# A change to a kernel

A Trainium2 kernel in Tile for eight cores. Each change is traced through the code before it is run; then its result is given, and at the end why.

## The inputs

The reference program's inputs, by name, type and shape, before any split over the cores:

~~~text
x: bfloat16 [2708, 128]
adj: bfloat16 [2708, 2708]
L0_gnn_W: bfloat16 [128, 128]
L0_gnn_b: bfloat16 [128]
L1_gnn_W: bfloat16 [128, 128]
L1_gnn_a: bfloat16 [1, 256]
L2_gnn_weight: bfloat16 [128, 128]
L2_gnn_bias: bfloat16 [128]
L3_gnn_node_weight: bfloat16 [256, 128]
L3_gnn_node_bias: bfloat16 [128]
L3_gnn_edge_weight: bfloat16 [128, 128]
L3_gnn_edge_bias: bfloat16 [128]
~~~

## The kernel

This version passes the check below. Parts that the changes do not touch are left out, as marked.

~~~python
import numpy as np
import math
import concourse.bass as bass
import concourse.tile as tile
from concourse import mybir
from concourse.kernels.custom_comms.mesh import tile_mesh_allgather_device
from concourse.masks import make_identity
F32 = mybir.dt.float32
BF16 = mybir.dt.bfloat16
AF = mybir.ActivationFunctionType
OP = mybir.AluOpType
AX = mybir.AxisListType
N = 2708
D = 128
P = 113
R = 339
S = 2712
G = 24
KT = 22
MAGIC = 12582912.0
BIG = 3.0e38
QC = 768
GROUPS = [list(range(8))]
LN2 = math.log(2.0)
MAXN = 0.996
ATH_MAX = 0.5 * math.log((1 + MAXN) / (1 - MAXN))
def input_shard_spec():
    return {}
def kernel(tc, ins, outs):
    nc = tc.nc
    x, adj, out = ins["x"], ins["adj"], outs[0]
    pid = nc.partition_id()
    start = nc.s_assert_within(pid * R - (pid // 7) * 4, 0, 2369)
    pd = nc.dram_tensor("pd", [2816, 2 * R], BF16)
    at_dram = nc.dram_tensor("at_dram", [S, R], BF16)
    import contextlib
    with contextlib.ExitStack() as ctx:
        const = ctx.enter_context(tc.tile_pool(name="const", bufs=1))
        big = ctx.enter_context(tc.tile_pool(name="big", bufs=1))
        work = ctx.enter_context(tc.tile_pool(name="work", bufs=2))
        attp = ctx.enter_context(tc.tile_pool(name="attp", bufs=3))
        pgp = ctx.enter_context(tc.tile_pool(name="pgp", bufs=16))
        ps = ctx.enter_context(
            tc.tile_pool(name="ps", bufs=6, space=bass.MemoryType.PSUM)
        )
        psh = ctx.enter_context(
            tc.tile_pool(name="psh", bufs=1, space=bass.MemoryType.PSUM)
        )
        def psum(shape, dt=F32):
            return ps.tile(shape, dt, tag="a", name="pst")
        def T(shape, dt, name, pool=const, tag=None):
            return pool.tile(shape, dt, name=name, tag=tag or name)
        def tss(out_, in0, s1, op0, s2=None, op1=None, eng=None):
            eng = eng or nc.vector
            if op1 is None:
                eng.tensor_scalar(out_, in0, s1, None, op0)
            else:
                eng.tensor_scalar(out_, in0, s1, s2, op0, op1)
        E_ = mybir.EngineType
# ... lines 60 to 64 left out
        HC = N // 2
        arow = T([P, 3, N], BF16, "arow", big)
        adj_own = adj[bass.ds(start, R), :].rearrange("(p t) k -> p t k", t=3)
        for h in range(2):
            for t in range(3):
# ... lines 70 to 74 left out
        nc.gpsimd.dma_start(
            out=x_own[:], in_=x[bass.ds(start, R), :].rearrange("(p t) f -> p t f", t=3)
        )
        wcat = T([D, 130], BF16, "wcat")
# ... lines 79 to 90 left out
        )
        we = T([D, D], BF16, "we")
        nc.sync.dma_start(out=we[:], in_=ins["L3_gnn_edge_weight"][:, :])
        for q, nm in enumerate(["L2_gnn_bias", "L3_gnn_node_bias", "L3_gnn_edge_bias"]):
            nc.gpsimd.dma_start(
                out=rows[:, q + 1, :], in_=ins[nm][:].partition_broadcast(D)
            )
        b2col = T([D, 1], BF16, "b2col")
        nc.gpsimd.dma_start(out=b2col[:], in_=ins["L2_gnn_bias"][:].unsqueeze(1))
        dblk = T([P, 3, R], BF16, "dblk")
        nc.gpsimd.dma_start(
            out=dblk[:],
            in_=adj[bass.ds(start, R), bass.ds(start, R)].rearrange("(p t) k -> p t k", t=3),
        )
        gp = nc.gpsimd
        I32 = mybir.dt.int32
        kvi = T([P, 8, 3], I32, "kvi")
        gp.iota(kvi[:], pattern=[[P, 8], [8 * P, 3]], base=0, channel_multiplier=1)
        gri = T([P, 8, 3, 2], I32, "gri")
        gp.iota(gri[:, :, :, 0], pattern=[[0, 8], [0, 3]], base=0, channel_multiplier=1)
        gp.iota(gri[:, :, :, 1], pattern=[[1, 8], [8, 3]], base=0, channel_multiplier=0)
        msk = T([P, 3], I32, "msk")
        gp.memset(msk[:], -4096)
        mabs = T([P, 1], I32, "mabs")
        gp.memset(mabs[:], 0x7FFFFFFF)
        m127 = T([P, 3], I32, "m127")
        gp.memset(m127[:], 127)
        mhi = T([P, 3], I32, "mhi")
        gp.memset(mhi[:], 0x3F80)
        dupv = T([P, 8, 3], F32, "dupv")
        gp.memset(dupv[:], -BIG)
        gp.memset(dupv[0:2, 7, 0:1], BIG)
        gp.memset(dupv[0:1, 7, 1:3], BIG)
        ones = T([P, 2, P], BF16, "ones")
        gp.memset(ones[:, 0, :], 1.0)
        gp.memset(ones[:, 1, :], -0.5)
        i128h = T([P, KT], I32, "i128h")
        gp.iota(i128h[:], pattern=[[D, KT]], base=0, channel_multiplier=0)
        i128 = T([P, D], I32, "i128")
        gp.iota(i128[:], pattern=[[1, D]], base=0, channel_multiplier=0)
        tri1 = T([D, D], BF16, "tri1")
        tri2 = T([D, D], BF16, "tri2")
        gp.memset(tri1[:], 1.0)
        gp.memset(tri2[:], 1.0)
        gp.affine_select(
            out=tri1[:], in_=tri1[:], pattern=[[1, D]], compare_op=OP.is_gt,
            fill=0.0, base=0, channel_multiplier=-1,
        )
        gp.affine_select(
            out=tri2[:], in_=tri2[:], pattern=[[-1, D]], compare_op=OP.is_ge,
            fill=0.0, base=0, channel_multiplier=1,
        )
        tsci = T([D, 1], I32, "tsci")
        gp.iota(tsci[:], pattern=[[0, 1]], base=0, channel_multiplier=1)
        tsc = T([D, 1], F32, "tsc")
        gp.tensor_copy(tsc[:], tsci[:])
        gp.memset(tsc[64:D, :], BIG)
        gp.tensor_scalar(tsc[32:64, :], tsc[32:64, :], -1.0, 32.0, OP.mult, OP.add)
        gp.affine_select(
            out=tsc[:], in_=tsc[:], pattern=[[0, 1]], compare_op=OP.not_equal,
            fill=-1.0, base=-22, channel_multiplier=1,
        )
        wz = T([D, 512], BF16, "wz")
        gp.memset(wz[:], 0.0)
        eqz = T([D, KT * D], BF16, "eqz")
        zsel = T([P, 3, D], BF16, "zsel")
        gp.memset(zsel[:], 0.0)
        wrep64 = T([D, D], BF16, "wrep64")
        gp.memset(wrep64[:], 0.0)
        dmask = T([P, 3, R], BF16, "dmask")
        gp.memset(dmask[:], 0.0)
        gp.affine_select(
            out=dmask[:], in_=dmask[:], pattern=[[1, 3], [-1, R]],
            compare_op=OP.not_equal, fill=1.0, base=0, channel_multiplier=3,
        )
        nc.scalar.preload_act_table_set("natural_log_exp_and_others")
        cst = T([D, 8], F32, "cst")
        vals = [1e-5, 1.0, -18 * LN2, 18 * LN2]
        for q, v_ in enumerate(vals):
            nc.vector.memset(cst[:, q : q + 1], v_)
        def cc(q, p=P):
            return cst[0:p, q : q + 1]
        def act(o, i, f, bias=None, scale=None, accum=None):
            kw = {}
            if bias is not None:
                kw["bias"] = bias
            if scale is not None:
                kw["scale"] = scale
            if accum is not None:
                kw["accum_out"] = accum
            nc.scalar.activation(o, i, f, **kw)
        def tt(o, a, b, op):
            nc.vector.tensor_tensor(o, a, b, op)
        def stt(o, a, s, b, op0, op1, accum=None):
            nc.vector.scalar_tensor_tensor(o, a, s, b, op0, op1, accum_out=accum)
        def exch(pairs):
            with tc.collective(
                replica_groups=GROUPS, shared_outs=[d for d, _, _ in pairs],
                sems=len(pairs),
            ) as col:
                incs = [
                    col.remote_dma_broadcast_einops(d, s, remote_sem=col.sems[q], repeat=pat)
                    for q, (d, s, pat) in enumerate(pairs)
                ]
                for q, (d, s, pat) in enumerate(pairs):
                    col.wait_inc(col.sems[q], incs[q], acquire=[d])
        def gather3(dst, src):
            with tc.collective(
                replica_groups=GROUPS, shared_outs=[dst[:]], sems=3
            ) as col:
                incs = [
                    col.remote_dma_broadcast_einops(
                        dst[:, t], src[:, t, :], remote_sem=col.sems[t],
                        repeat="R p f -> S p R f",
                    )
                    for t in range(3)
                ]
                for t in range(3):
                    col.wait_inc(col.sems[t], incs[t], acquire=[dst[:, t]])
        def warm(n):
            pt = psum([D, 512])
            for _ in range(n):
                nc.tensor.matmul(pt[:], ident[:], wz[:], start=True, stop=True)
        junk = T([P, N], BF16, "junk", big)
        dpart = T([P, 3, 4], F32, "dpart")
        Q = HC // 2
        for h in range(2):
            for t in range(3):
                lo = h * HC
                nc.vector.tensor_reduce(
                    dpart[:, t, 2 * h : 2 * h + 1], arow[0:P, t, lo : lo + Q], AX.X, OP.add
                )
                act(
                    junk[:, 0:Q], arow[0:P, t, lo + Q : lo + HC], AF.Identity,
                    accum=dpart[:, t, 2 * h + 1 : 2 * h + 2],
                )
        deg = T([P, 3], F32, "deg")
        nc.vector.tensor_reduce(deg[:], dpart[:], AX.X, OP.add)
        tss(deg[:], deg[:], 1.0, OP.add)
        dg = T([P, 3], F32, "dg")
        tss(dg[:], deg[:], 1e-18, OP.max)
        act(dg[:], dg[:], AF.Ln)
        act(dg[:], dg[:], AF.Exp, scale=-0.5)
        d_own = T([P, 3], F32, "d_own")
        stt(d_own[:], deg[:], 0.0, dg[:], OP.is_gt, OP.mult)
        dxo = T([P, 3, D], BF16, "dxo")
        for t in range(3):
            tss(dxo[:, t, :], x_own[:, t, :], d_own[:, t : t + 1], OP.mult)
        dx_all = T([P, 3, 8, D], BF16, "dx_all", big, "sh1")
        gather3(dx_all, dxo)
        at = T([P, G, R], BF16, "at", big)
        def kcol(g):
            return min(R * (g % 8), N - R) + g // 8
        pairs = [(t * 8 + c, t * 8 + c + 1) for c in range(0, 8, 2) for t in range(3)]
        for n, (ga, gb) in enumerate(pairs):
            if n < 2:
                pt = psh.tile([P, 2, 3, 114], BF16, tag=("acc_s", "hacc")[n], name="pth")
            else:
                pt = psum([P, 2, 3, 114], BF16)
            for q, g in enumerate((ga, gb)):
                lo = kcol(g)
                for t in range(3):
                    nc.tensor.transpose(
# ... lines 254 to 275 left out
        def tanh_pos(o, u, tmp):
            act(tmp, u, AF.Exp, scale=-2.0)
            act(tmp, tmp, AF.Ln, bias=cc(1, D))
            act(tmp, tmp, AF.Exp, scale=-1.0)
            tss(o, tmp, 2.0, OP.mult, -1.0, OP.add)
# ... lines 281 to 283 left out
        def hyper_bias():
# ... lines 285 to 287 left out
            yield
            tss(sb[:, 1:2], sb[:, 0:1], 1e-30, OP.max)
            act(sb[:, 2:3], sb[:, 1:2], AF.Ln, scale=2.0**36)
            act(sb[:, 3:4], sb[:, 2:3], AF.Exp, scale=0.5, bias=cc(2, D))
# ... lines 292 to 296 left out
            tss(sb[:, 5:6], sb[:, 6:7], 2.0, OP.mult, -1.0, OP.add)
            tss(sb[:, 5:6], sb[:, 5:6], MAXN, OP.min)
            tt(sb[:, 5:6], sb[:, 5:6], sb[:, 4:5], OP.mult)
            tss(hbrow[:], rows[:, 1, :], sb[:, 5:6], OP.mult)
# ... lines 301 to 303 left out
            yield
            pt = psum([D, 1])
            nc.tensor.matmul(pt[:], w2[:], hbcol[:], start=True, stop=True)
            nc.vector.tensor_copy(w2cat[:, D : D + 1], pt[:])
            yield
        w0t = T([D, D], BF16, "w0t")
        pt = psum([D, D], BF16)
        nc.tensor.transpose(pt[:], w0[:], ident[:])
        nc.scalar.copy(w0t[:], pt[:])
        w2cat = T([D, 129], BF16, "w2cat")
        pt = psum([D, D], BF16)
        nc.tensor.transpose(pt[:], w2[:], ident[:])
        nc.scalar.copy(w2cat[:, 0:D], pt[:])
        absum = T([P, 3], F32, "absum")
        for t in range(2):
            act(junk[:], arow[0:P, t, :], AF.Abs, accum=absum[:, t : t + 1])
        junkw = T([D, D], F32, "junkw")
        wa = T([D, 2], F32, "wa")
        for q in range(2):
            tt(junkw[:], wcat[:, 0:D], abc[:, q * D : (q + 1) * D], OP.mult)
            nc.vector.tensor_reduce(wa[:, q : q + 1], junkw[:], AX.X, OP.add)
            nc.vector.tensor_copy(wcat[:, D + q : D + q + 1], wa[:, q : q + 1])
        warep1 = T([D, D], BF16, "warep1")
        nc.vector.tensor_copy(warep1[:], wcat[:, D + 1 : D + 2].to_broadcast([D, D]))
        nc.vector.tensor_copy(
            wrep64[:, 0:32], wcat[:, D : D + 1].to_broadcast([D, 32])
        )
        xb = T([P, 3, D], F32, "xb")
        for t in range(3):
            tt(xb[:, t, :], x_own[:, t, :], rows[0:P, 0, :], OP.add)
        grf = T([P, 24, 2], F32, "grf")
        nc.vector.tensor_copy(grf[:], gri[:].rearrange("p c t u -> p (c t) u"))
        nc.vector.memset(grf[0:2, 21, :], 0.0)
        nc.vector.memset(grf[0:1, 22:24, :], 0.0)
        kvio = T([P, 3], I32, "kvio")
        gro = T([P, 3, 4], F32, "gro")
        dupo = T([P, 3], F32, "dupo")
        nc.vector.tensor_copy(gro[:, :, 0:2], grf[:, bass.ds(pid * 3, 3), :])
        for o_, s_ in ((kvio, kvi), (dupo, dupv)):
            nc.vector.tensor_copy(
                o_[:], s_[:].rearrange("p c t -> p (c t)")[:, bass.ds(pid * 3, 3)]
            )
        identf = T([D, D], F32, "identf")
        nc.vector.tensor_copy(identf[:], ident[:])
        agg = psum([D, R])
        order = [g for pr in pairs for g in pr]
        for n, g in enumerate(order):
            if n == 1:
                for t in range(3):
                    nc.tensor.matmul(
                        agg[:, t * P : (t + 1) * P], dxo[:, t, :], ident[0:P, 0:P],
                        start=False, stop=False, skip_group_check=True,
                    )
            nc.tensor.matmul(
                agg[:], dx_all[:, g // 8, g % 8, :], at[:, g, :],
                start=(n == 0), stop=(n == G - 1),
            )
        st = T([D, R], BF16, "st")
        hp = [psum([P, D]) for _ in range(3)]
        y = T([P, 3, D], F32, "y")
        for t in range(3):
# ... lines 365 to 368 left out
        class LN:
            def __init__(self, name):
                self.s = T([P, 3, 6], F32, name + "s")
                self.mv = T([P, 3, 2], F32, name + "m")
                self.r = T([P, 3], F32, name + "r")
                self.xb = T([P, 3, D], BF16, name + "b")
            def bn(self, y, t):
                nc.vector.bn_stats(self.s[:, t, :], y[:, t, :])
            def aggr(self, t):
                nc.vector.bn_aggr(self.mv[:, t, :], self.s[:, t, :])
            def rstd(self, t):
                act(self.r[:, t : t + 1], self.mv[:, t, 1:2], AF.Ln, bias=cc(0))
                act(self.r[:, t : t + 1], self.r[:, t : t + 1], AF.Exp, scale=-0.5)
# ... lines 382 to 394 left out
            def norm(self, o, y, t):
                tss(
                    o[:, t, :], y[:, t, :], self.mv[:, t, 0:1], OP.subtract,
                    self.r[:, t : t + 1], OP.mult,
                )
        def transpose_rows(xo, name):
            o = T([D, 3, P], BF16, name)
            for t in range(3):
                pt = psum([D, P], BF16)
                nc.tensor.transpose(pt[:], xo[:, t, :], ident[0:P, 0:P])
                nc.vector.tensor_copy(o[:, t, :], pt[:])
            return o
        l1 = LN("ln1")
        l1.run(
            y,
            lambda t: stt(
                y[:, t, :], hp[t][:], d_own[:, t : t + 1], xb[:, t, :], OP.mult, OP.add
            ),
            l1.rstd,
        )
        for t in range(3):
            l1.norm(l1.xb, y, t)
        x1t3 = transpose_rows(l1.xb, "x1t3")
        x1t = x1t3[:].rearrange("p t i -> p (t i)")
        pt = psum([P, 3, 2])
        for t in range(3):
            nc.tensor.matmul(
                pt[:, t, :], x1t3[:, t, :], wcat[:, D : D + 2], start=True, stop=True
            )
        warm(3)
        act(junk[:], arow[0:P, 2, :], AF.Abs, accum=absum[:, 2:3])
        rcs = T([P, 3, 2], F32, "rcs")
        nc.vector.tensor_copy(rcs[:], pt[:])
        key = T([P, 3], F32, "key")
        tss(key[:], rcs[:, :, 1], 1e-30, OP.add)
        tt(key[:].bitcast(I32), key[:].bitcast(I32), msk[:], OP.bitwise_and)
        tt(key[:].bitcast(I32), key[:].bitcast(I32), kvio[:], OP.bitwise_or)
        pk = T([P, 6], F32, "pk")
        nc.vector.tensor_copy(pk[:, 3:6], rcs[:, :, 0])
        tt(pk[:, 0:3], key[:], dupo[:], OP.max)
        kc = T([P, 8, 6], F32, "kc")
        exch([(kc[:], pk[:], "R p f -> S p R f")])
        def bcast_rows(cols, name):
            pt = psum([P, R])
            for t in range(3):
                nc.tensor.matmul(
                    pt[:, t * P : (t + 1) * P], cols[:, t : t + 1].to_broadcast([P, P]),
                    identf[0:P, 0:P], start=True, stop=True,
                )
            return T([P, R], F32, name), pt
        keyrow, keyp = bcast_rows(pk[:, 0:3], "keyrow")
        crow, crowp = bcast_rows(pk[:, 3:6], "crow")
        warm(4)
        kbf = T([P, 3], BF16, "kbf")
        nc.vector.tensor_copy(kbf[:], key[:])
        x1s = T([D, 3, P], BF16, "x1s")
        nc.vector.tensor_copy(x1s[:], x1t3[:])
        nc.vector.tensor_copy(gro[:, :, 2], kbf[:])
        tt(gro[:, :, 3], key[:], kbf[:], OP.subtract)
        grb = T([P, 3, 4], BF16, "grb")
        nc.vector.tensor_copy(grb[:], gro[:])
        nc.vector.tensor_copy(keyrow[:], keyp[:])
        x1t_all = T([D, 3, 8, P], BF16, "x1t_all", big)
        gather3(x1t_all, x1s)
        NACT = ([g for g in range(G) if g % 8 in (1, 4, 6)], [3, 6, 8, 11])
        NPOOL = ([], [5, 9, 13])
        class Count:
            def __init__(self, kind, name):
                self.kind, self.name = kind, name
                self.cnt = psum([P, R])
                self.pre = {}
            def compare(self, g):
                c, t0 = g % 8, g // 8
                k_ = kc[:, c, t0 : t0 + 1]
                pool_ = g in NPOOL[self.kind]
                cmp_ = attp.tile(
                    [P, R], BF16, name="cmpp" if pool_ else "cmp", bufs=3 if pool_ else 8
                )
                eng = gp if pool_ else nc.vector
                if g in NACT[self.kind]:
                    if self.kind == 0:
                        act(cmp_[:], keyrow[:], AF.Sign, bias=k_, scale=-1.0)
                    else:
                        act(cmp_[:], crow[:], AF.Sign, bias=k_)
                elif self.kind == 0:
                    tss(cmp_[:], keyrow[:], k_, OP.is_gt, eng=eng)
                else:
                    tss(cmp_[:], crow[:], k_, OP.add, 0.0, OP.is_lt, eng=eng)
                self.pre[g] = cmp_
            def emit(self, g0, g1):
                for g in range(g0, g1):
                    if g not in self.pre:
                        self.compare(g)
                    nc.tensor.matmul(
                        self.cnt[:], ones[:, 1 if g in NACT[self.kind] else 0, :],
                        self.pre[g][:], start=(g == 0), stop=(g == G - 1),
                    )
            def magic(self):
                o = T([P, 3], F32, self.name)
                jk = attp.tile([P, 3, P], F32, name="jk", bufs=1)
                for t in range(3):
                    stt(
                        jk[:, t, :], self.cnt[:, t * P : (t + 1) * P], 1.0,
                        identf[0:P, 0:P], OP.mult, OP.mult, accum=o[:, t : t + 1],
                    )
                tss(o[:], o[:], 0.5 * P * len(NACT[self.kind]) - 0.25, OP.add, MAGIC, OP.add)
                return o
        v = T([P, G, D], BF16, "v", big)
        wx = T([D, G * P], BF16, "wx", big)
        xt_flat = x1t_all[:].rearrange("p t r f -> p (t r f)")
        def project(n):
            pt = psum([D, 452])
            nc.tensor.matmul(
                pt[:], wrep64[:], xt_flat[:, n * 452 : (n + 1) * 452], start=True, stop=True
            )
            act(wx[:, n * 452 : (n + 1) * 452], pt[:], AF.Exp, scale=-0.99)
            pt = psum([P, 4, D])
            for q in range(4):
                g = n * 4 + q
                nc.tensor.matmul(
                    pt[:, q, :], xt_flat[:, g * P : (g + 1) * P], wcat[:, 0:D],
                    start=True, stop=True,
                )
            nc.scalar.copy(v[:, n * 4 : n * 4 + 4, :], pt[:])
        rank = Count(0, "rank")
        rank.emit(0, G)
        nc.scalar.copy(crow[:], crowp[:])
        cpos = Count(1, "posc")
        for g in NPOOL[1]:
            cpos.compare(g)
        rk = rank.magic()
        rlo = T([P, 3], I32, "rlo")
        rhi = T([P, 3], I32, "rhi")
        tt(rlo[:], rk[:].bitcast(I32), m127[:], OP.bitwise_and)
        tt(rhi[:], rk[:].bitcast(I32), mhi[:], OP.bitwise_and)
        oc = T([P, 3, D], BF16, "oc")
        od = T([P, 3, 4, KT], BF16, "od")
        o22 = T([P, 3, KT], BF16, "o22")
        tt(
            oc[:], i128[:].unsqueeze(1).to_broadcast([P, 3, D]),
            rlo[:].unsqueeze(2).to_broadcast([P, 3, D]), OP.is_equal,
        )
        tt(
            o22[:], i128h[:].unsqueeze(1).to_broadcast([P, 3, KT]),
            rhi[:].unsqueeze(2).to_broadcast([P, 3, KT]), OP.is_equal,
        )
        for t in range(3):
            tt(
                od[:, t, :, :], o22[:, t, :].unsqueeze(1).to_broadcast([P, 4, KT]),
                grb[:, t, :].unsqueeze(2).to_broadcast([P, 4, KT]), OP.mult,
            )
        for t in range(3):
            nc.vector.memset(x1t_all[:, t, 7, 0 : 2 if t == 0 else 1], 0.0)
        for n in range(2):
            project(n)
        prs = psum([D, 4 * KT])
        for t in range(3):
            nc.tensor.matmul(
                prs[:], oc[:, t, :], od[:, t, :, :].rearrange("p u f -> p (u f)"),
                start=(t == 0), stop=(t == 2),
            )
        rs_own = T([D, 4 * KT], BF16, "rs_own")
        nc.vector.tensor_copy(rs_own[:], prs[:])
        rs_all = T([D, 8, 4 * KT], BF16, "rs_all")
        exch([(rs_all[:], rs_own[:], "R p f -> S p R f")])
        project(2)
        project(3)
        cpos.emit(0, 13)
        hs = T([P, 3], F32, "hs")
        act(hs[:], rcs[:, :, 1], AF.Exp)
        for t in range(3):
            tss(zsel[:, t, 22:23], absum[:, t : t + 1], 0.0, OP.is_equal)
        wp = T([P, 8, 3], F32, "wp")
        act(wp[:], kc[:, :, 3:6], AF.Exp, scale=-0.99)
        rsum = T([D, 4, KT], F32, "rsum")
        sidx = T([D, KT], mybir.dt.uint32, "sidx")
        for h in range(2):
            nc.vector.tensor_reduce(
                rsum[:, 2 * h : 2 * h + 2, :].rearrange("p u f -> p (u f)"),
                rs_all[:, :, 2 * h * KT : 2 * (h + 1) * KT].rearrange("p r f -> p f r"),
                AX.X, OP.add,
            )
            if h == 0:
                stt(sidx[:], rsum[:, 1, :], float(P), rsum[:, 0, :], OP.mult, OP.add)
        rsrt = T([D, KT], F32, "rsrt")
        tt(rsrt[:], rsum[:, 2, :], rsum[:, 3, :], OP.add)
        er = T([D, KT], F32, "er")
        eq = T([D, KT], F32, "eq")
        act(er[:], rsrt[:], AF.Exp)
        act(eq[:], rsrt[:], AF.Exp, scale=0.01)
        ats = T([D, KT, R], BF16, "ats", big, "negm")
        def gather1(T_):
            kp = D if T_ < KT - 1 else 20
            gp.indirect_dma_start(
                ats[0:kp, T_, :], None, at_dram[:, :],
                bass.IndirectOffsetOnAxis(ap=sidx[0:kp, T_ : T_ + 1], axis=0),
            )
        for T_ in range(8):
            gather1(T_)
        def kp_of(T_):
            return D if T_ < KT - 1 else 20
        us = {}
        def stage_u(T_):
            kp = kp_of(T_)
            u1 = attp.tile([D, D], BF16, name="u1", bufs=6)
            u2 = attp.tile([D, D], BF16, name="u2", bufs=6)
            tss(u1[0:kp, :], tri1[0:kp, :], eq[0:kp, T_ : T_ + 1], OP.mult)
            act(u2[0:kp, :], tri2[0:kp, :], AF.Copy, scale=er[0:kp, T_ : T_ + 1])
            us[T_] = (u1, u2)
        nc.vector.tensor_copy(eqz[:, 0 : KT * D : D + 1], eq[:])
        nc.vector.tensor_copy(eqz[:, 32 : KT * D : D + 1], er[:])
        for T_ in range(4):
            stage_u(T_)
        cpos.emit(13, G)
        posc = cpos.magic()
        tss(posc[:], posc[:], -MAGIC, OP.add)
        pos_all = T([P, 8, 3], F32, "pos_all")
        exch([(pos_all[:], posc[:], "R p f -> S p R f")])
        for T_ in range(8, KT):
            gather1(T_)
        ybc = T([P, R], BF16, "ybc")
        posu = T([P, 8, 3], mybir.dt.uint32, "posu")
        tj = T([P, 8, 3], F32, "tj")
        tjb = T([P, 2, G], BF16, "tjb")
        coef = T([D, G * P], BF16, "coef", big)
        def positions():
            nc.vector.tensor_copy(posu[:], pos_all[:])
            tss(tj[:], pos_all[:], -63.5, OP.add, 1.0 / D, OP.mult)
            tss(tj[:], tj[:], MAGIC, OP.add, -MAGIC, OP.add)
            tjf = tj[:].rearrange("p c t -> p (c t)")
            nc.vector.tensor_copy(tjb[:, 0, :], tjf)
            tss(tjb[:, 1, :], tjf, -1.0, OP.mult)
            for h in range(2):
                nc.vector.tensor_copy(
                    tjr[:, h, :, :], tjb[:, h, :].unsqueeze(1).to_broadcast([P, 32, G])
                )
        def coefs(n):
            pt = psum([D, 4, P])
            for q in range(4):
                g = 4 * n + q
                nc.tensor.matmul(
                    pt[:, q, :],
                    tjr[:].rearrange("p h m g -> p (h m) g")[:, :, g % 8 * 3 + g // 8],
                    ident[0:P, 0:P], start=True, stop=True,
                )
            sl = slice(n * 452, (n + 1) * 452)
            stt(
                coef[:, sl], pt[:].rearrange("p q i -> p (q i)"), tsc[:, 0:1], wx[:, sl],
                OP.is_gt, OP.mult,
            )
        acc_s = psh.tile([D, R], F32, name="acc_s")
        def stage_b(T_):
            kp = kp_of(T_)
            m = D if T_ < KT - 1 else 32
            a_ = ats[0:kp, T_, :]
            p1, p2 = psum([D, R]), psum([D, R])
            nc.tensor.matmul(p1[0:m, :], us[T_][0][0:kp, 0:m], a_, start=True, stop=True)
            nc.tensor.matmul(p2[0:m, :], us[T_][1][0:kp, 0:m], a_, start=True, stop=True)
# ... lines 653 to 656 left out
            pb = attp.tile([D, 2 * R], BF16, name="pb", bufs=6)
# ... lines 658 to 662 left out
        def scale_ident(g):
            act(
                dwt[:, g, :], ident[0:P, 0:P], AF.Copy,
                scale=wp[:, g % 8, g // 8 : g // 8 + 1],
            )
        def denominator(g):
            tss(
                dns[:, g, :], ybc[:], wp[:, g % 8, g // 8 : g // 8 + 1], OP.mult,
                1.0, OP.max,
            )
        for g in range(12):
            scale_ident(g)
        for T_ in range(KT):
            stage_b(T_)
            if T_ + 4 < KT:
                stage_u(T_ + 4)
            if T_ in (1, 3):
                project(4 + T_ // 2)
            if T_ >= 10:
                scale_ident(T_ + 2)
            if T_ == 4:
                pt = psum([P, R])
                nc.tensor.matmul(pt[:], warep1[:, 0:P], x1t, start=True, stop=True)
                act(ybc[:], pt[:], AF.Exp, scale=-0.99)
            if T_ == 5:
                positions()
            if 6 <= T_ < KT - 1:
                denominator(T_ - 6)
        for t in range(3):
            nc.tensor.matmul(
                acc_s[:, t * P : (t + 1) * P], zsel[:, t, :], ident[0:P, 0:P],
                start=False, stop=(t == 2), skip_group_check=True,
            )
        sco = T([D, R], BF16, "sco")
        nc.vector.tensor_copy(sco[:], acc_s[:])
        hb = hyper_bias()
        next(hb)
        coefs(0)
        next(hb)
        for n in range(1, 6):
            coefs(n)
        next(hb)
        for g in range(KT - 7, G):
            denominator(g)
        pgs = []
        for g in range(G):
            pg = pgp.tile([P, 2 * R], BF16, name="pg")
            nc.gpsimd.indirect_dma_start(
                pg[:], None, pd[:, :],
                bass.IndirectOffsetOnAxis(ap=posu[:, g % 8, g // 8 : g // 8 + 1], axis=0),
            )
            pgs.append(pg)
        hacc = psh.tile([P, 3, D], F32, name="hacc")
        def accumulate(att, g):
            for t in range(3):
                nc.tensor.matmul(
                    hacc[:, t, :], att[:, t * P : (t + 1) * P], v[:, g, :],
                    start=(g == 0 and t == 0), stop=(g == G - 1), skip_group_check=True,
                )
        def warm_s(n, w=R):
            for _ in range(n):
                nc.tensor.matmul(
                    acc_s[:, 0:w], ident[:], wz[:, 0:w], start=True, stop=True,
                    skip_group_check=True,
                )
        st_ = {}
        warm_s(12)
        def f_num(g):
            c, t0 = g % 8, g // 8
            w_ = wp[:, c, t0 : t0 + 1]
            num = psum([P, R])
            nc.tensor.matmul(
                num[:], coef[:, g * P : (g + 1) * P], sco[:], start=True, stop=False
# ... lines 736 to 743 left out
        def f_sq(g):
            e = st_[g]
            e["sq"] = attp.tile([P, R], F32, name="sq")
            if g % 2:
                tt(
                    e["sq"][:].bitcast(I32), e["num"][:].bitcast(I32),
                    mabs[:].to_broadcast([P, R]), OP.bitwise_and,
                )
            else:
                act(e["sq"][:], e["num"][:], AF.Square)
            e["nd"] = attp.tile([P, R], BF16, name="nd", bufs=6)
            tt(e["nd"][:], e["num"][:], dns[:, g, :], OP.mult)
        def f_ln(g):
            e = st_[g]
            e["ln"] = attp.tile([P, R], F32, name="lsq")
            act(e["ln"][:], e["sq"][:], AF.Ln)
        def f_exp(g):
            e = st_[g]
            e["rec"] = attp.tile([P, R], BF16, name="rec")
            act(e["rec"][:], e["ln"][:], AF.Exp, scale=-2.0 if g % 2 else -1.0)
        def f_att(g):
            e = st_[g]
            att = attp.tile([P, R], BF16, name="att")
            tt(att[:], e["nd"][:], e["rec"][:], OP.mult)
            accumulate(att, g)
            if g < G - 5:
                warm_s(1, 256)
            elif g < G - 2:
                warm_s(1)
        for n in range(G + 6):
            for lag, stage in ((0, f_num), (2, f_sq), (3, f_ln), (4, f_exp), (6, f_att)):
                if 0 <= n - lag < G:
                    stage(n - lag)
        stt(hs[:], absum[:], 0.0, hs[:], OP.is_gt, OP.mult)
        next(hb)
        h1 = T([P, 3, D], BF16, "h1")
# ... lines 780 to 788 left out
        for g in range(0, G, 6):
            tss(posm[:, g : g + 6, :], at[:, g : g + 6, :], 0.0, OP.is_gt)
        def aggregate(op_all):
            f = op_all[:].rearrange("p t r f -> p (t r) f")
            o = [psum([P, D]) for _ in range(3)]
            for s_ in range(3):
                if s_ < 2:
# ... lines 796 to 810 left out
        def center(t):
            tss(l2.xb[:, t, :], yb[:, t, :], mv2[:, t, 0:1], OP.subtract)
        l2.run(yb, lambda t: tt(yb[:, t, :], hh[t][:], x1f[:, t, :], OP.add), center)
        q_ = {}
        def sc(nm, n=3):
            if nm not in q_:
                q_[nm] = T([P, n], F32, "q_" + nm)
            return q_[nm][:]
        tss(sc("v128"), mv2[:, :, 1], 128.0, OP.mult, 1e-19, OP.max)
        act(sc("lve"), mv2[:, :, 1], AF.Ln, bias=cc(0))
        act(sc("lv"), sc("v128"), AF.Ln)
        x2t = transpose_rows(l2.xb, "x2t")
        mx = [psum([P, 129]) for _ in range(3)]
        for t in range(3):
            nc.tensor.matmul(mx[t][:], x2t[:, t, :], w2cat[:], start=True, stop=True)
        tt(sc("lx2"), sc("lv"), sc("lve"), OP.subtract)
        act(sc("xn"), sc("lx2"), AF.Exp, scale=0.5)
        jq = T([P, 3, D], F32, "jq", tag="xb")
        sc("ssm")
        for t in range(3):
            act(jq[:, t, :], mx[t][:, 0:D], AF.Square, accum=sc("ssm")[:, t : t + 1])
        tss(sc("xc"), sc("xn"), 1.0 - 1e-7, OP.min)
        act(sc("l1"), sc("xc"), AF.Ln, bias=cc(1))
        act(sc("l2"), sc("xc"), AF.Ln, scale=-1.0, bias=cc(1))
        sc("p")
        for t in range(3):
            nc.vector.tensor_copy(sc("p")[:, t : t + 1], mx[t][:, D : D + 1])
        tss(sc("smc"), sc("ssm"), 1e-19, OP.max)
        tt(sc("ath"), sc("l1"), sc("l2"), OP.subtract)
        act(sc("lm"), sc("smc"), AF.Ln)
        tt(sc("ld"), sc("lm"), sc("lv"), OP.subtract)
        act(sc("ratio"), sc("ld"), AF.Exp, scale=0.5)
        tt(sc("u2"), sc("ath"), sc("ratio"), OP.mult)
        act(sc("imn"), sc("lm"), AF.Exp, scale=-0.5)
        act(sc("a"), sc("u2"), AF.Exp, scale=-1.0)
        act(l2.r[:], sc("lve"), AF.Exp, scale=-0.5)
        stt(sc("pim"), sc("p"), 2.0, sc("imn"), OP.mult, OP.mult)
        def tanh_of(a, o):
            tss(sc("da"), a, 1.0, OP.add)
            tss(sc("na"), a, -1.0, OP.mult, 1.0, OP.add)
            nc.vector.reciprocal(sc("rd"), sc("da"))
            tt(o, sc("na"), sc("rd"), OP.mult)
        tanh_of(sc("a"), sc("th"))
        tss(sc("m"), sc("th"), MAXN, OP.min)
        stt(sc("xy2"), sc("th"), MAXN, sc("pim"), OP.min, OP.mult)
        stt(sc("mi"), sc("th"), MAXN, sc("imn"), OP.min, OP.mult)
        tt(sc("m2"), sc("m"), sc("m"), OP.mult)
        tss(sc("sy"), sc("xy2"), y2[0:P, :], OP.add)
        tss(sc("c1"), sc("xy2"), 1.0, OP.add)
        tt(sc("S"), sc("m2"), sc("sy"), OP.add)
        stt(sc("dn"), sc("m2"), y2[0:P, :], sc("c1"), OP.mult, OP.add)
        sd = sc("sd", 6)
        tss(sd[:, 0:3], sc("S"), 1e-30, OP.max)
        tss(sd[:, 3:6], sc("dn"), 1e-15, OP.max)
        act(sc("L", 6), sd, AF.Ln, scale=2.0**36)
        tss(sc("A"), sc("xy2"), y2p1[0:P, :], OP.add)
        tss(sc("B"), sc("m2"), -1.0, OP.mult, 1.0, OP.add)
        tt(sc("ami"), sc("A"), sc("mi"), OP.mult)
        tt(sc("ldn"), sc("L")[:, 0:3], sc("L")[:, 3:6], OP.subtract)
        tt(sc("ls"), sc("L")[:, 0:3], sc("L")[:, 3:6], OP.add)
        act(sc("n"), sc("ldn"), AF.Exp, scale=0.5)
        act(sc("isq"), sc("ls"), AF.Exp, scale=-0.5)
        tss(sc("n1"), sc("n"), MAXN, OP.min, 1.0, OP.add)
        tss(sc("n2"), sc("n"), MAXN, OP.min, -1.0, OP.add)
        act(sc("l1"), sc("n1"), AF.Ln)
        act(sc("l2"), sc("n2"), AF.Ln, scale=-1.0)
        tt(sc("bb"), sc("B"), sc("isq"), OP.mult)
        tt(sc("aal"), sc("ami"), sc("isq"), OP.mult)
        tt(sc("f"), sc("l1"), sc("l2"), OP.subtract)
        stt(sc("FB"), sc("f"), 2.0**35, sc("bb"), OP.mult, OP.mult)
        stt(sc("FA"), sc("f"), 2.0**35, sc("aal"), OP.mult, OP.mult)
        xt = T([P, 3, D], BF16, "xt")
        for t in (1, 2):
            act(jq[:, t, :], hbrow[0:P, :], AF.Identity, scale=sc("FB")[:, t : t + 1])
        tss(jq[:, 0, :], hbrow[0:P, :], sc("FB")[:, 0:1], OP.mult)
        for t in range(3):
            stt(
                xt[:, t, :], mx[t][:, 0:D], sc("FA")[:, t : t + 1], jq[:, t, :],
                OP.mult, OP.add,
# ... lines 890 to 904 left out
        for t in range(3):
            tss(rs[:, t, :], sp[t][:], 0.0, OP.max)
            act(jq[:, t, :], sp[t][:], AF.Square, accum=ss[:, t : t + 1])
            stt(
                jr[:, t, :], rs[:, t, :], 1.0, rs[:, t, :], OP.mult, OP.mult,
                accum=ss[:, 3 + t : 4 + t],
            )
        ls = T([P, 6], F32, "ls")
        tss(ss[:], ss[:], 1e-30, OP.max)
        act(ls[:], ss[:], AF.Ln, scale=2.0**36)
        tss(sc("x0"), ls[:, 0:3], -0.5, OP.mult, math.log(ATH_MAX) + 18 * LN2, OP.add)
        tss(sc("h1"), ls[:, 3:6], 0.5, OP.mult, -18 * LN2, OP.add)
        stt(sc("lun"), sc("x0"), 0.0, sc("h1"), OP.min, OP.add)
        act(sc("irs"), ls[:, 3:6], AF.Exp, scale=-0.5)
        act(sc("un"), sc("lun"), AF.Exp)
        act(sc("a"), sc("un"), AF.Exp, scale=-2.0)
        tss(sc("irs"), sc("irs"), 2.0**18, OP.mult)
        tanh_of(sc("a"), sc("th"))
        stt(sc("de"), sc("th"), MAXN, sc("irs"), OP.min, OP.mult)
        yc = T([P, 3, D], F32, "yc")
        l3 = LN("ln3")
        l3.run(
            yc,
            lambda t: stt(
                yc[:, t, :], rs[:, t, :], sc("de")[:, t : t + 1], x2f[:, t, :],
                OP.mult, OP.add,
# ... lines 931 to 939 left out
        tt(jd[:], dblk[:], dmask[:], OP.mult)
        nc.vector.tensor_reduce(diag[:], jd[:], AX.X, OP.add)
        base = T([P, 3, D], F32, "base", tag="x1f")
        x3f = T([P, 3, D], F32, "x3f")
        for t in range(3):
            l3.norm(x3f, yc, t)
        tss(x3f[:], x3f[:], 2.0, OP.mult)
        for t in range(3):
            stt(
                base[:, t, :], nbeb[0:P, :], diag[:, t : t + 1], x3f[:, t, :],
                OP.mult, OP.add,
            )
        x3v = x3_all[:].rearrange("p t r f -> p (t r) f")
        warm_s(34)
        sides = []
        for q, m in enumerate((at, posm, negm)):
            pt = psum([D, R])
            for g in range(G):
                nc.tensor.matmul(
# ... lines 959 to 971 left out
        ws = [we[:], wn[:, 0, :], wn[:, 1, :]]
        o3 = [psum([P, D]) for _ in range(3)]
        for q in range(3):
            for t in range(3):
# ... lines 976 to 981 left out
        l4.run(
            yd, lambda t: tt(yd[:, t, :], o3[t][:], base[:, t, :], OP.add), l4.rstd
        )
        for t in range(3):
            l4.norm(l4.xb, yd, t)
        o_all = T([P, 8, 3, D], BF16, "o_all", big, "sh1")
        halves = ((0, 64), (64, P))
        with tc.collective(
            replica_groups=GROUPS, shared_outs=[o_all[:]], sems=2
        ) as col:
            incs = [
# ... lines 993 to 995 left out
                )
                for q, (a, b) in enumerate(halves)
            ]
            for q, (a, b) in enumerate(halves):
                col.wait_inc(col.sems[q], incs[q], acquire=[o_all[a:b]])
        for a, b in halves:
# ... lines 1002 to 1004 left out
            )
            a2 = max(a, 2)
            nc.scalar.dma_start(
                out=out[2369 + 3 * a2 : 2369 + 3 * b, :].rearrange("(p t) f -> p t f", t=3),
# ... lines 1009 to 1015 left out
~~~

## The check

Each version is built for the chip and then run in the instruction-level simulator with its race detector on. The run must end, and the outputs must be finite and agree with the reference within bounds. A version can fail by a data race, a semaphore race, a deadlock, NaN or inf, wrong values, a read of memory that it has not written, or a refusal by the build. The simulator fills memory that was never written with NaN and refuses most reads of bytes that still belong to an earlier tile. Tile gives a tile its slot at its first write; tiles of one tag take their slots in the order in which the code first writes them, while other ready work may be reordered; a deadlock over slots is found when the kernel is built. The race detector takes semaphore waits and drains, with what follows from them, as order. Queue order serves between TensorE's matmuls and transposes, except in the row-tile case below; on another engine it does not order a compute instruction's write after an earlier compute instruction's read, whatever the distance. It also counts as data races, when nothing orders them, two engines on one PSUM bank and 32-partition quadrant, reads included; two matmuls from different row tiles of one tiling mode into one bank and quadrant; and two Pool instructions in which different Q7 cores both read or both write the same 16 partitions, the cores being counted from each operand's start partition. A wait on an engine's compute instruction covers its earlier compute instructions. Most reads of SBUF or PSUM bytes last written under another tensor's name are refused, padding included.

## Change 1, to the kernel above

~~~diff
--- before.py
+++ after.py
@@ -106,9 +106,6 @@
         I32 = mybir.dt.int32
         kvi = T([P, 8, 3], I32, "kvi")
         gp.iota(kvi[:], pattern=[[P, 8], [8 * P, 3]], base=0, channel_multiplier=1)
-        gri = T([P, 8, 3, 2], I32, "gri")
-        gp.iota(gri[:, :, :, 0], pattern=[[0, 8], [0, 3]], base=0, channel_multiplier=1)
-        gp.iota(gri[:, :, :, 1], pattern=[[1, 8], [8, 3]], base=0, channel_multiplier=0)
         msk = T([P, 3], I32, "msk")
         gp.memset(msk[:], -4096)
         mabs = T([P, 1], I32, "mabs")
@@ -226,13 +223,12 @@
                 )
         deg = T([P, 3], F32, "deg")
         nc.vector.tensor_reduce(deg[:], dpart[:], AX.X, OP.add)
-        tss(deg[:], deg[:], 1.0, OP.add)
         dg = T([P, 3], F32, "dg")
-        tss(dg[:], deg[:], 1e-18, OP.max)
+        tss(dg[:], deg[:], 1.0, OP.add, 1e-18, OP.max)
         act(dg[:], dg[:], AF.Ln)
         act(dg[:], dg[:], AF.Exp, scale=-0.5)
         d_own = T([P, 3], F32, "d_own")
-        stt(d_own[:], deg[:], 0.0, dg[:], OP.is_gt, OP.mult)
+        stt(d_own[:], deg[:], -1.0, dg[:], OP.is_gt, OP.mult)
         dxo = T([P, 3, D], BF16, "dxo")
         for t in range(3):
             tss(dxo[:, t, :], x_own[:, t, :], d_own[:, t : t + 1], OP.mult)
@@ -331,18 +327,14 @@
         xb = T([P, 3, D], F32, "xb")
         for t in range(3):
             tt(xb[:, t, :], x_own[:, t, :], rows[0:P, 0, :], OP.add)
-        grf = T([P, 24, 2], F32, "grf")
-        nc.vector.tensor_copy(grf[:], gri[:].rearrange("p c t u -> p (c t) u"))
-        nc.vector.memset(grf[0:2, 21, :], 0.0)
-        nc.vector.memset(grf[0:1, 22:24, :], 0.0)
         kvio = T([P, 3], I32, "kvio")
-        gro = T([P, 3, 4], F32, "gro")
+        gro = T([P, 3, 2], F32, "gro")
         dupo = T([P, 3], F32, "dupo")
-        nc.vector.tensor_copy(gro[:, :, 0:2], grf[:, bass.ds(pid * 3, 3), :])
         for o_, s_ in ((kvio, kvi), (dupo, dupv)):
             nc.vector.tensor_copy(
                 o_[:], s_[:].rearrange("p c t -> p (c t)")[:, bass.ds(pid * 3, 3)]
             )
+        nc.vector.tensor_copy(gro[:, :, 0], kvio[:])
         identf = T([D, D], F32, "identf")
         nc.vector.tensor_copy(identf[:], ident[:])
         agg = psum([D, R])
@@ -424,13 +416,13 @@
         warm(3)
         act(junk[:], arow[0:P, 2, :], AF.Abs, accum=absum[:, 2:3])
         rcs = T([P, 3, 2], F32, "rcs")
+        key = T([P, 3], F32, "key")
+        pk = T([P, 6], F32, "pk")
+        tss(key[:], pt[:, :, 1], 1e-30, OP.add)
         nc.vector.tensor_copy(rcs[:], pt[:])
-        key = T([P, 3], F32, "key")
-        tss(key[:], rcs[:, :, 1], 1e-30, OP.add)
         tt(key[:].bitcast(I32), key[:].bitcast(I32), msk[:], OP.bitwise_and)
+        nc.vector.tensor_copy(pk[:, 3:6], rcs[:, :, 0])
         tt(key[:].bitcast(I32), key[:].bitcast(I32), kvio[:], OP.bitwise_or)
-        pk = T([P, 6], F32, "pk")
-        nc.vector.tensor_copy(pk[:, 3:6], rcs[:, :, 0])
         tt(pk[:, 0:3], key[:], dupo[:], OP.max)
         kc = T([P, 8, 6], F32, "kc")
         exch([(kc[:], pk[:], "R p f -> S p R f")])
@@ -445,18 +437,13 @@
         keyrow, keyp = bcast_rows(pk[:, 0:3], "keyrow")
         crow, crowp = bcast_rows(pk[:, 3:6], "crow")
         warm(4)
-        kbf = T([P, 3], BF16, "kbf")
-        nc.vector.tensor_copy(kbf[:], key[:])
         x1s = T([D, 3, P], BF16, "x1s")
         nc.vector.tensor_copy(x1s[:], x1t3[:])
-        nc.vector.tensor_copy(gro[:, :, 2], kbf[:])
-        tt(gro[:, :, 3], key[:], kbf[:], OP.subtract)
-        grb = T([P, 3, 4], BF16, "grb")
-        nc.vector.tensor_copy(grb[:], gro[:])
+        nc.vector.tensor_copy(gro[:, :, 1], key[:])
         nc.vector.tensor_copy(keyrow[:], keyp[:])
         x1t_all = T([D, 3, 8, P], BF16, "x1t_all", big)
         gather3(x1t_all, x1s)
-        NACT = ([g for g in range(G) if g % 8 in (1, 4, 6)], [3, 6, 8, 11])
+        NACT = ([g for g in range(G) if g % 8 in (1, 4, 6)], [3, 6, 8, 11, 16])
         NPOOL = ([], [5, 9, 13])
         class Count:
             def __init__(self, kind, name):
@@ -527,9 +514,9 @@
         rhi = T([P, 3], I32, "rhi")
         tt(rlo[:], rk[:].bitcast(I32), m127[:], OP.bitwise_and)
         tt(rhi[:], rk[:].bitcast(I32), mhi[:], OP.bitwise_and)
-        oc = T([P, 3, D], BF16, "oc")
-        od = T([P, 3, 4, KT], BF16, "od")
-        o22 = T([P, 3, KT], BF16, "o22")
+        oc = T([P, 3, D], F32, "oc")
+        od = T([P, 3, 2, KT], F32, "od")
+        o22 = T([P, 3, KT], F32, "o22")
         tt(
             oc[:], i128[:].unsqueeze(1).to_broadcast([P, 3, D]),
             rlo[:].unsqueeze(2).to_broadcast([P, 3, D]), OP.is_equal,
@@ -540,44 +527,36 @@
         )
         for t in range(3):
             tt(
-                od[:, t, :, :], o22[:, t, :].unsqueeze(1).to_broadcast([P, 4, KT]),
-                grb[:, t, :].unsqueeze(2).to_broadcast([P, 4, KT]), OP.mult,
+                od[:, t, :, :], o22[:, t, :].unsqueeze(1).to_broadcast([P, 2, KT]),
+                gro[:, t, :].unsqueeze(2).to_broadcast([P, 2, KT]), OP.mult,
             )
         for t in range(3):
             nc.vector.memset(x1t_all[:, t, 7, 0 : 2 if t == 0 else 1], 0.0)
-        for n in range(2):
-            project(n)
-        prs = psum([D, 4 * KT])
+        project(0)
+        prs = psum([D, 2 * KT])
         for t in range(3):
             nc.tensor.matmul(
                 prs[:], oc[:, t, :], od[:, t, :, :].rearrange("p u f -> p (u f)"),
                 start=(t == 0), stop=(t == 2),
             )
-        rs_own = T([D, 4 * KT], BF16, "rs_own")
+        rs_own = T([D, 2 * KT], F32, "rs_own")
         nc.vector.tensor_copy(rs_own[:], prs[:])
-        rs_all = T([D, 8, 4 * KT], BF16, "rs_all")
+        rs_all = T([D, 8, 2 * KT], F32, "rs_all")
         exch([(rs_all[:], rs_own[:], "R p f -> S p R f")])
+        cpos.emit(0, 9)
+        project(1)
         project(2)
-        project(3)
-        cpos.emit(0, 13)
         hs = T([P, 3], F32, "hs")
         act(hs[:], rcs[:, :, 1], AF.Exp)
-        for t in range(3):
-            tss(zsel[:, t, 22:23], absum[:, t : t + 1], 0.0, OP.is_equal)
         wp = T([P, 8, 3], F32, "wp")
         act(wp[:], kc[:, :, 3:6], AF.Exp, scale=-0.99)
-        rsum = T([D, 4, KT], F32, "rsum")
         sidx = T([D, KT], mybir.dt.uint32, "sidx")
-        for h in range(2):
+        rsrt = T([D, KT], F32, "rsrt")
+        for h, o_ in enumerate((sidx, rsrt)):
             nc.vector.tensor_reduce(
-                rsum[:, 2 * h : 2 * h + 2, :].rearrange("p u f -> p (u f)"),
-                rs_all[:, :, 2 * h * KT : 2 * (h + 1) * KT].rearrange("p r f -> p f r"),
+                o_[:], rs_all[:, :, h * KT : (h + 1) * KT].rearrange("p r f -> p f r"),
                 AX.X, OP.add,
             )
-            if h == 0:
-                stt(sidx[:], rsum[:, 1, :], float(P), rsum[:, 0, :], OP.mult, OP.add)
-        rsrt = T([D, KT], F32, "rsrt")
-        tt(rsrt[:], rsum[:, 2, :], rsum[:, 3, :], OP.add)
         er = T([D, KT], F32, "er")
         eq = T([D, KT], F32, "eq")
         act(er[:], rsrt[:], AF.Exp)
@@ -605,7 +584,10 @@
         nc.vector.tensor_copy(eqz[:, 32 : KT * D : D + 1], er[:])
         for T_ in range(4):
             stage_u(T_)
-        cpos.emit(13, G)
+        for t in range(3):
+            tss(zsel[:, t, 22:23], absum[:, t : t + 1], 0.0, OP.is_equal)
+        cpos.emit(9, G)
+        project(3)
         posc = cpos.magic()
         tss(posc[:], posc[:], -MAGIC, OP.add)
         pos_all = T([P, 8, 3], F32, "pos_all")
@@ -686,8 +668,9 @@
                 act(ybc[:], pt[:], AF.Exp, scale=-0.99)
             if T_ == 5:
                 positions()
-            if 6 <= T_ < KT - 1:
-                denominator(T_ - 6)
+            if 6 <= T_ < KT - 2:
+                for g in range(min(2 * (T_ - 6), T_ + 2), min(2 * (T_ - 5), T_ + 3)):
+                    denominator(g)
         for t in range(3):
             nc.tensor.matmul(
                 acc_s[:, t * P : (t + 1) * P], zsel[:, t, :], ident[0:P, 0:P],
@@ -702,7 +685,7 @@
         for n in range(1, 6):
             coefs(n)
         next(hb)
-        for g in range(KT - 7, G):
+        for g in range(22, G):
             denominator(g)
         pgs = []
         for g in range(G):
~~~

### Trace

1. The hunks, in order.
 - (a) `gri` and its two iotas go.
 - (b) `deg` loses its in-place `+1`. `dg` fuses add and max, and `d_own` compares with -1.
 - (c) `grf` and its zeroing memsets go. `gro` shrinks to [P,3,2], column 0 taken from `kvio`.
 - (d) `key` reads `pt[:, :, 1]` from PSUM directly, and the `pk` writes are reordered.
 - (e) `kbf` and `grb` go. `gro[:, :, 1]` is `key`, and `NACT[1]` gains 16.
 - (f) `oc`, `od`, `o22`, `rs_own` and `rs_all` become F32, and `prs` is [D,44].
 - (g) `project(0..3)` and `cpos.emit` are re-interleaved, with the split at 9.
 - (h) `rsum` goes. Two reductions write `sidx` (uint32) and `rsrt`.
 - (i) The `zsel` column writes move later.
 - (j) `denominator` runs on a new schedule.

2. Hunk (b). Before, `deg` held s+1 and the mask was s+1 > 0. Now `deg` holds s and the mask is s > -1, the same condition. `dg` is max(s+1, 1e-18) either way. The tensor_scalar takes two immediates with `OP.add`, `OP.max`, a form used elsewhere as `OP.mult, ..., OP.max`. No other printed line reads `deg`.

3. Hunks (a), (c): is the index the same number? Removed: `stt(sidx[:], rsum[:, 1, :], float(P), rsum[:, 0, :], ...)` gave 113*(c+8t)+p. The iota `pattern=[[P, 8], [8 * P, 3]]`, channel_multiplier 1, gives 113c+904t+p. For c=7, t=2, p=112 both give 2711. `kvio` holds this core's three columns through `bass.ds(pid * 3, 3)`, and the new copy to `gro[:, :, 0]` comes after that loop. int32 to fp32 is exact below 2^24.

4. Does losing `memset(grf[0:2, 21, :], 0.0)` and its companion corrupt an index? Those entries are c=7 with t=0, p=0..1, and t=1,2 with p=0: four duplicated rows. `dupv` is BIG at exactly the same places, so `pk` there is BIG and each has rank 2708, the count of real keys below BIG. 2708 = 21*128 + 20, so all four land on partition 20 of column 21. The gather uses `kp = D if T_ < KT - 1 else 20`, partitions 0..19 for T_=21. Element [20,21] of `sidx` therefore holds a sum of four indices that nobody fetches. Its key column was already a sum of four unmasked keys, since `kbf` was copied from `key`, so `er` and `eq` there keep their old magnitude. The removed zeros protected nothing that is read.

5. Hunk (d). Two DVE instructions now read the `pt` bank, `tss(key[:], pt[:, :, 1], ...)` and the `rcs` copy. Both are on one engine and each has a single PSUM input, which VectorE may read. `warm(3)` writes its own psum tile, another bank. `pk[:, 3:6]` reads `rcs` after the copy, and `pk[:, 0:3]` follows the or with `kvio`. Both halves are written before `exch`.

6. Hunk (e). Group 16 is c=0, t0=2. `act(cmp_[:], crow[:], AF.Sign, bias=k_)` weighted by -0.5 gives +0.5 for a negative sum and -0.5 for a positive one. `magic` adds 0.5*113*len(NACT[1]), now 5 groups, taken from the same list. BIG occurs only in c=7 (g = 7, 15, 23), none in the list. 16 is not in `NPOOL[1]`, so it uses tag "cmp". Counts are preserved.

7. Hunk (f), operands. `oc` and `od` are both F32, so the matmul has two fp32 operands. `bcast_rows` already does that with `pk` and `identf`, whose products must match `kc` closely for the comparisons to work. `prs` takes 44*4 = 176 bytes of one bank, three matmuls with start at t=0 and stop at t=2. `o22[:, t, :].unsqueeze(1)` broadcasts to [P,2,22], and `gro[:, t, :].unsqueeze(2)` to the same shape. Both columns of `gro` are written earlier, and the key column is a copy of `key` that nothing later alters. Each rank is held by one row except the shared 2708, so the sum has one nonzero term and the index is not rounded.
 Exchange payload: 88*2 = 176 bytes before, 44*4 = 176 now, with one semaphore and the same pattern.

8. Hunk (h). `rs_all[:, :, h*KT:(h+1)*KT]` rearranged to [128,22,8] and reduced on X gives [128,22], matching both outputs. h=0 is the index (u=0), h=1 the key (u=1). Is the uint32 output of an add reduction a hazard? VectorE computes in fp32 and the sum is an integer of at most 2711, or a few thousand at [20,21]. The converted value is exact, and the output is four bytes wide. `stt` previously wrote uint32 into the same tile. Whether the builder objects to an integer reduction output is not printed and the Trainium skill does not say. Some doubt remains here.

9. Hunk (g), PSUM tag "a" with 6 slots. First writes now run: project(0) two tiles, `prs`, `cpos.cnt`, project(1) two, project(2) two, project(3) two, then the stage_b tiles. Only `cnt` lives long. It is held from its g=0 matmul to `magic`. While held, five slots serve project tiles, each freed by its own Exp or copy. Can `cnt` wait on something queued behind it for a slot? Its inputs are compares from `crow`, `kc` and SBUF slots. "cmp" has 8 slots, freed by the matmul of the same group. "cmpp" has three tiles in three slots (5, 9, 13), all precomputed. project(3) needs only `x1t_all` and weights. No cycle forms. The loop still runs `project(4)` and `project(5)`, so all 24 groups of `v` and `wx` are filled before `coefs`. The x1t_all memsets still precede project(0).

10. Hunk (i). `zsel[:, t, 22:23]` is read by the matmuls after the T_ loop, and the write now sits just before `cpos.emit(9, G)`, earlier than that. `absum` column 2 is written in the layer-1 part. Ordered by Tile.

11. Hunk (j), run by hand. T_=6: min(0,8)..min(2,9) gives 0,1. T_=9: 6,7. T_=12: 12,13. T_=13: min(14,15)..min(16,16) gives 14,15. T_=14: 16 only. T_=15: 17. T_=19: min(26,21)..min(28,22) gives 21. The tail `range(22, G)` adds 22, 23. All 24 are covered once. `ybc` is written at T_=4 and `wp` before. The first write of `dns` stays at T_=6, so any slot it takes is claimed where it was; its declaration is left out.

12. Space: `oc` grows 768 bytes per partition, `o22` 132. `gri`, `grf`, `rsum`, `grb`, `kbf` and half of `gro` give back about 790. Net growth is about 0.1 KiB, and the total cannot be formed. Left-out lines in stage_b, f_num, aggregate, run and hyper_bias cannot be checked for removed names; the printed uses of those names are all gone.

13. Weighing: no fault was found in values, order or slots. The riskiest new access is the direct uint32 reduction of `rs_all` together with unmasked duplicates. It is closed by one nonzero term per rank and by `kp` = 20 in `gather1`. The residual doubt is a builder check on that reduction. The version is expected to pass.

Verdict before the run: it passes the check (chance of passing: 83 in 100).

### Result

The version was refused by the build.

~~~text
ValueError: Not accumulating in float32! This might be a precision bug. Fix or silence `with nc.allow_low_precision(reason=...):`
~~~

## Trying a fix

Steps 8 and 13 named this builder risk but left it as a doubt. `Not accumulating in float32` meets the h=0 `tensor_reduce`, whose output is now uint32 `sidx`. The repair tried here is an F32 sum, then a converting copy; every other printed add reduction already writes F32, so only this one changes.

~~~diff
--- before.py
+++ after.py
@@ -553,9 +553,11 @@
         sidx = T([D, KT], mybir.dt.uint32, "sidx")
         rsrt = T([D, KT], F32, "rsrt")
-        for h, o_ in enumerate((sidx, rsrt)):
+        sidf = T([D, KT], F32, "sidf")
+        for h, o_ in enumerate((sidf, rsrt)):
             nc.vector.tensor_reduce(
                 o_[:], rs_all[:, :, h * KT : (h + 1) * KT].rearrange("p r f -> p f r"),
                 AX.X, OP.add,
             )
+        nc.vector.tensor_copy(sidx[:], sidf[:])
         er = T([D, KT], F32, "er")
         eq = T([D, KT], F32, "eq")
~~~

Both reductions now write F32, and `sidx` is filled by a float-to-uint32 `tensor_copy`, as `posu` is. The fetched indices are integers up to 2711, so the conversion is exact. `sidf` adds 88 bytes per partition, still about 0.2 KiB net over the original, and the total is unknown. The refusal came at build, so a later slot, race or value fault could still be hidden, though none is seen. Chance of passing: 85 in 100.

The patched version passed the check.

The run confirms that an F32 sum followed by a converting `tensor_copy` builds and passes the whole check; it was not run on a chip. The patch cures the fault for the check. It gives up the direct write of `sidx`, at the price of one tile and one copy. "every other printed add reduction already writes F32" is too strong: the declaration of `diag` is left out.

## Why change 1 failed

The rule comes from the message: the builder wants an add reduction to accumulate in float32, and it judges that by the output tile's dtype, as the patched version bears out. Before the change `rsum`, an F32 tile, took both sums, although `rs_all` was BF16. The uint32 values of `sidx` came from `stt`, an elementwise instruction without `accum`, so no reduction wrote an integer tile.

On a chip. The build refuses this version, so no program exists and nothing reaches a chip.

The trace in hindsight. Step 8 went wrong. It reached the right line, asked "Is the uint32 output of an add reduction a hazard?", and answered with value exactness. It then left the builder's objection as "not printed", and step 13 carried it as residual doubt under a pass. Exact values do not answer a check on the output's dtype. The printed add reductions of the earlier kernel, into `dpart`, `deg`, `wa`, `rsum` and `diag`, show no uint32 target; those with printed declarations are F32. Step 8's "`stt` previously wrote uint32 into the same tile" was no precedent, since that `stt` is no reduction.

Step 4 holds: the four duplicated rows all have rank 2708, so they share the position [20,21], which `gather1` does not fetch. The other counts hold: `denominator` covers 0 to 23 once, and the exchange payload stays 176 bytes.

To carry over. When a change removes a float32 intermediate and lets an add `tensor_reduce` write an integer or other non-float32 tile, check the output dtype against the builder's accumulation check. Exact values do not satisfy that check; a float32 sum followed by a converting copy does. The message also offers `nc.allow_low_precision(reason=...)`, which silences the check.
